# A change to a kernel

A Trainium2 kernel in raw Bass. Each change is traced through the code before it is run; then its result is given, and at the end why.

## The inputs

From the reference program:

~~~python
kernel_name = 'mk_perceiver_d1_seqx_r2_258c3a'
~~~

The reference program's inputs, by name, type and shape:

~~~text
x: float32 [16, 64, 512]
ctx_1024: float32 [16, 1601, 512]
mask_BxSxS2_ik1: int32 [16, 64, 1601]
L0_xattn_gamma: float32 [512]
L0_xattn_beta: float32 [512]
L0_attn_W_qkv: float32 [1536, 512]
L0_attn_W_out: float32 [512, 512]
L0_ffn_router_w: float32 [8, 512]
L0_ffn_expert_w1: float32 [8, 2048, 512]
L0_ffn_expert_w2: float32 [8, 512, 2048]
~~~

## The kernel

This version passes the check below. Parts that the changes do not touch are left out, as marked.

~~~python
from contextlib import ExitStack
import concourse.bass as bass
from concourse import mybir
ALU = mybir.AluOpType
ACT = mybir.ActivationFunctionType
AX = mybir.AxisListType
F32 = mybir.dt.float32
F32R = mybir.dt.float32r
I32 = mybir.dt.int32
P = 128
BATCH, SEQ, D = 16, 64, 512
T = 1601
TILES = BATCH * SEQ // P
KC = D // P
BLK = 512
CHUNKS = -(-T // P)
T_REST = T - (CHUNKS - 1) * P
NBLK = -(-T // BLK)
EXPERTS, FFN = 8, 2048
FB = FFN // BLK
FC = FFN // P
WB, WBLK = 2 * FB, KC * BLK
TOP_K = 2
TOKENS = TILES * P
SLOTS = (TOP_K * TOKENS + EXPERTS * (P - 1)) // P
ROOM = TOKENS // P
PLACES = EXPERTS * ROOM + 1
SCALE = float(D) ** -0.5
EPS = 1e-5
MASKED = -9000000000000000.0
LIMIT = 2.0 ** 53
HUGE = 3.0e38
GUESS = float(0x5F3759DF)
NEWTON = 3
C_ID, C_TRI, C_ONE, C_ME, C_SPARE, C_EXP = 0, P, 2 * P, 3 * P, 3 * P + 1, 3 * P + 2
C_ROOM = C_EXP + EXPERTS
C_SLOT = C_ROOM + EXPERTS
C_END = C_SLOT + SLOTS * EXPERTS
FILLS_BLK = [2 * KC] * (NBLK - 1) + [2]
FIRST_FILL = [1 + sum(FILLS_BLK[:n]) for n in range(NBLK)]
QK_FILLS = 1 + sum(FILLS_BLK)
P_FILLS = -(-CHUNKS // 4)
FILLS = QK_FILLS + P_FILLS
BANKS = 3
def by_act(r):
    return r % 3 != 2
def upto(r, act):
    return sum(by_act(x) == act for x in range(r + 1))
def count_at(j, r, n_qk, n_all, n_r):
    if isinstance(j, int) and j == -1:
        return n_r
    if isinstance(j, int) and j == TILES - 1:
        return n_all * j + n_r
    return j * n_all + (n_qk + n_r)
def filled_at(j, r):
    return count_at(j, r, QK_FILLS, FILLS, r + 1)
def copied_at(j, r):
    act = by_act(r)
    return act, count_at(j, r, upto(QK_FILLS - 1, act), upto(FILLS - 1, act), upto(r, act))
def bank_before(j, r):
    last = isinstance(j, int) and j == TILES - 1
    if r >= BANKS and not (last and r < QK_FILLS + BANKS):
        return j, r - BANKS
    if isinstance(j, int) and j == -1:
        return None
    top = QK_FILLS if isinstance(j, int) and j == 0 else FILLS
    return j - 1, max(x for x in range(top) if x % BANKS == r % BANKS)
class Steps:
    def __init__(self, engine, semaphore):
        self.engine, self.semaphore, self.before, self.n = engine, semaphore, 0, 0
    def then_next(self, instruction):
        instruction.then_inc(self.semaphore, 1)
        self.n += 1
        self.engine.wait_ge(self.semaphore, self.before + self.n)
    def enter(self, turn, per_turn):
        self.start = self.before + self.n
        self.before, self.n, self.per_turn = turn * per_turn + self.start, 0, per_turn
    def leave(self, turns):
        assert self.n == self.per_turn, self.n
        self.before, self.n = self.start + turns * self.per_turn, 0
def build(nc, x, ctx_in, mask, gamma, beta, w_qkv, w_out, w_router, w1, w2, consts, acc):
    tokens_x = nc.dram_tensor("tokens_x", (TOKENS + P, D), F32, kind="Internal").ap()
    slots_m = nc.dram_tensor("slots_m", (PLACES * P, 2), F32, kind="Internal").ap()
    with ExitStack() as stack:
        def sb(name, shape, dt=F32):
            return stack.enter_context(nc.sbuf_tensor(name, shape, dt))
        def sem(name):
            return stack.enter_context(nc.semaphore(name))
        res = sb("res", [P, TILES * D])
        cst = sb("cst", [P, C_END])
        small = sb("small", [P, 64])
        route = sb("route", [P, 1100])
        zeros = sb("zeros", [P, D])
        nobody = sb("nobody", [P, PLACES, 2])
        with nc.sbuf_tensor("arena", [P, 44358], F32) as arena:
            pass
        with nc.sbuf_tensor("before_w", [P, 13312], F32), nc.sbuf_tensor("w_raw_space", [P, WB, WBLK], F32) as w_raw_space:
            pass
        low_space = sb("low_space", [P, 12288], F32R)
        rows_space = sb("rows_space", [P, 2 * D])
        w_low = sb("w_low", [P, WB, WBLK], F32R)
        h_parts = sb("h_parts", [P, 2, FC, P], F32R)
        hid = sb("hid", [P, FFN])
        yb_space = sb("yb_space", [P, 2 * D])
        sb("gap", [P, 384])
        mid_space = sb("mid_space", [P, 6144], F32R)
        def view(at, *dims):
            n = 1
            for d in dims:
                n *= d
            a = arena[:, at:at + n]
            if len(dims) == 2:
                a = a.rearrange("p (a b) -> p a b", a=dims[0])
            if len(dims) == 3:
                a = a.rearrange("p (a b c) -> p a b c", a=dims[0], b=dims[1])
            return a
        ident = cst[:, C_ID:C_ID + P]
        before_me = cst[:, C_TRI:C_TRI + P]
        ones = cst[:, C_ONE:C_ONE + P]
        me = cst[:, C_ME:C_ME + 1]
        spare = cst[:, C_SPARE:C_SPARE + 1]
        expert_no = cst[:, C_EXP:C_EXP + EXPERTS]
        room_at = cst[:, C_ROOM:C_ROOM + EXPERTS]
        slot_no = cst[:, C_SLOT:C_END].rearrange("p (s e) -> p s e", e=EXPERTS)
        ctxb = [view(i * 2 * CHUNKS * D, 2, CHUNKS, D) for i in range(2)]
        ctxT = [view(26624 + i * 4096, 2, KC, BLK) for i in range(2)]
        mask_sb = arena[:, 34816:34816 + T].bitcast(I32)
        bound = arena[:, 36418:36418 + T]
        prob = arena[:, 38020:38020 + T]
        probT = view(39622, CHUNKS, P)
        xqT = [view(41286 + i * D, KC, P) for i in range(2)]
        xq = arena[:, 42310:42310 + D]
        att = arena[:, 42822:42822 + D]
        gam = arena[:, 43334:43334 + D]
        bet = arena[:, 43846:43846 + D]
        wqkv_sb = view(0, 3, KC, D)
        wo_sb = view(6144, KC, D)
        rw_sb = view(12288, KC, EXPERTS)
        SELF = 29696
        xn = [arena[:, SELF + i * D:SELF + (i + 1) * D] for i in range(2)]
        xnT = [view(SELF + (2 + i) * D, KC, P) for i in range(2)]
        qT = [view(SELF + (4 + i) * D, KC, P) for i in range(2)]
        kT = [view(SELF + (6 + i) * D, KC, P) for i in range(2)]
        vv = [arena[:, SELF + (8 + i) * D:SELF + (9 + i) * D] for i in range(2)]
        xr = [arena[:, SELF + (10 + i) * D:SELF + (11 + i) * D] for i in range(2)]
        cT = view(SELF + 12 * D, KC, P)
        xrT = view(SELF + 13 * D, KC, P)
        pr = [arena[:, SELF + 14 * D + i * P:SELF + 14 * D + (i + 1) * P] for i in range(2)]
        prT = arena[:, SELF + 14 * D + 2 * P:SELF + 14 * D + 3 * P]
        xg = [rows_space[:, i * D:(i + 1) * D] for i in range(2)]
        yb = [yb_space[:, i * D:(i + 1) * D] for i in range(2)]
        def flat(tensor, at_):
            return tensor[:, at_:at_ + WBLK]
        w_raw = [w_raw_space[:, b, :] for b in range(WB)]
        w_high = ([flat(low_space, 8192 + b * WBLK) for b in range(2)] + [flat(mid_space, b * WBLK) for b in range(3)]
# ... lines 156 to 163 left out
        def rt(*dims):
            n = dims[0] * (dims[1] if len(dims) == 2 else 1)
            a = route[:, at[0]:at[0] + n]
            at[0] += n
            return a.rearrange("p (a b) -> p a b", a=dims[0]) if len(dims) == 2 else a
        logit, logit2, tmp, rank = rt(EXPERTS), rt(EXPERTS), rt(EXPERTS), rt(EXPERTS)
        pick = [[rt(EXPERTS) for _ in range(TOP_K)] for _ in range(2)]
# ... lines 171 to 179 left out
        lots, ends = rt(EXPERTS), rt(EXPERTS + 1)
        past, before_f, weighed = rt(SLOTS, EXPERTS), rt(SLOTS), rt(SLOTS, EXPERTS)
        taken, slot_f = rt(SLOTS), rt(SLOTS)
        slot_e, slot_at = rt(SLOTS).bitcast(I32), rt(SLOTS).bitcast(I32)
        ps = stack.enter_context(nc.psum_tensor("ps", [P, 8 * BLK], F32))
        def bank(i, n=1):
            return ps[:, i * BLK:(i + n) * BLK]
        x_in, x_rest_in, cst_in, gb_in = sem("x_in"), sem("x_rest_in"), sem("cst_in"), sem("gb_in")
        ctx_here = [[sem(f"ctx_here{i}_{b}") for b in range(NBLK)] for i in range(2)]
        mask_in = sem("mask_in")
        a_own, v_own, p_own = sem("a_own"), sem("v_own"), sem("p_own")
        xq_ready = sem("xq_ready")
        filled = sem("filled")
        copied = {True: sem("copied_by_act"), False: sem("copied_by_dve")}
        scored = sem("scored")
        bound_ready = sem("bound_ready")
        masked = sem("masked")
        negtop_ready = sem("negtop_ready")
        exp_done = sem("exp_done")
# ... lines 199 to 231 left out
        block = stack.enter_context(nc.Block())
        def load_block(eng, e, b):
            w, n = (w1, b) if b < FB else (w2, b - FB)
            eng.dma_start(w_raw[b], w[bass.ds(e, 1), :, n * WBLK:(n + 1) * WBLK].rearrange("o p n -> p (o n)")
                          ).then_inc(raw_here[b], 16)
        def tile_of(j):
            return res[:, bass.ds(j * D, D)]
        def carry_waits(dve):
            dve.memset(small[:, 20:21], 0.0)
        def carry_pool_waits(pool, own):
            pool.wait_ge(p_own, own.before + own.n)
            pool.tensor_tensor(small[:, 22:23], small[:, 21:22], small[:, 21:22], ALU.add).then_inc(p_own, 1)
            own.n += 1
        def place(eng, j, p, par, r):
            o = bank(NBLK + r % BANKS)
            copy = eng.copy if by_act(r) else eng.tensor_copy
            if r == 0:
                return eng.mul(xqT[par], o.rearrange("p (k t) -> p k t", k=KC), SCALE)
            if r >= QK_FILLS:
                c = 4 * (r - QK_FILLS)
                if r < QK_FILLS + 2 and not (isinstance(j, int) and j == 0):
                    eng.wait_ge(pv_block, j * NBLK)
                if c + 4 <= CHUNKS:
                    return copy(probT[:, c:c + 4, :], o.rearrange("p (c q) -> p c q", c=4))
                return copy(probT[0:T_REST, c, :], o[0:T_REST, 0:P])
            blk = max(b for b in range(NBLK) if FIRST_FILL[b] <= r)
            n = r - FIRST_FILL[blk]
            if n < 2 and not (isinstance(p, int) and p == 0 and blk < 2):
                eng.wait_ge(scored, p * NBLK + (blk - 1))
            if blk < NBLK - 1:
                return copy(ctxT[blk % 2][:, n // KC, n % KC, :], o)
            return copy(ctxT[blk % 2][:, n, :, 0:T_REST], o.rearrange("p (k t) -> p k t", k=KC)[:, :, 0:T_REST])
        @block.sync
        def _(sp):
            def load_ctx(p, h, par):
                for blk in range(NBLK):
                    if not (isinstance(p, int) and p < 2):
                        sp.wait_ge(pv_block, p * NBLK + (blk + 1 - 2 * NBLK))
                    for b in range(2):
                        src = ctx_in[bass.ds(2 * p + b, 1), :, :]
                        if blk < NBLK - 1:
                            sp.dma_start(ctxb[par][:, b, 4 * blk:4 * blk + 4, :],
                                         src[:, blk * BLK:(blk + 1) * BLK, :].rearrange("o (c p) d -> p (o c) d", p=P)
                                         ).then_inc(ctx_here[par][blk], 16)
                        else:
                            sp.dma_start(ctxb[par][0:T_REST, b, CHUNKS - 1, :],
                                         src[:, (CHUNKS - 1) * P:T, :].rearrange("o p d -> p (o d)")
                                         ).then_inc(ctx_here[par][blk], 16)
            def load_mask(p):
                sp.dma_start(mask_sb, mask[bass.ds(p * P, P), :]).then_inc(mask_in, 16)
            sp.dma_start(res[:, 0:D], x[0:P, :]).then_inc(x_in, 16)
            sp.dma_start(cst[:], consts).then_inc(cst_in, 16)
            load_ctx(0, 0, 0)
            sp.dma_start(res[:, D:].rearrange("p (t d) -> p t d", d=D),
                         x[P:, :].rearrange("(t p) d -> p t d", p=P)).then_inc(x_rest_in, 16)
            load_mask(0)
            sp.dma_start(gam, gamma.partition_broadcast(P)).then_inc(gb_in, 16)
            sp.dma_start(bet, beta.partition_broadcast(P)).then_inc(gb_in, 16)
            load_ctx(1, 0, 1)
            sp.wait_ge(bound_ready, 1)
            load_mask(1)
            with sp.Fori(1, TILES // 2) as h:
                for par in range(2):
                    p = h * 2 + par
                    sp.wait_ge(bound_ready, p)
                    load_mask(p)
                    load_ctx(p, h, par)
            sp.wait_ge(pv_block, NBLK * (TILES - 1))
            sp.dma_start(wqkv_sb, w_qkv.rearrange("p (j k h) -> p j k h", j=3, k=KC)).then_inc(w_in, 16)
            sp.dma_start(wo_sb, w_out.rearrange("p (k h) -> p k h", k=KC)).then_inc(w_in, 16)
            sp.dma_start(rw_sb, w_router.rearrange("p (k e) -> p k e", k=KC)).then_inc(w_in, 16)
            sp.wait_ge(zero_set, 2)
            sp.dma_start(slots_m.rearrange("(s p) d -> p s d", p=P), nobody[:]).then_inc(zero_out, 16)
            sp.dma_start(tokens_x[TOKENS:TOKENS + P, :], zeros[:]).then_inc(zero_out, 16)
            sp.dma_start(acc[TOKENS:TOKENS + P, :], zeros[:]).then_inc(acc_set, 16)
            sp.wait_ge(pv_block, NBLK * TILES)
            for b in range(WB):
                load_block(sp, 0, b)
            with sp.Fori(0, TILES // 2) as h:
                for par in range(2):
                    t = h * 2 + par
                    sp.wait_ge(res2, t + 1)
                    sp.dma_start(acc[bass.ds(t * P, P), :], tile_of(t)).then_inc(acc_set, 16)
                    sp.wait_ge(xn2_ready, t + 1)
                    sp.dma_start(tokens_x[bass.ds(t * P, P), :], xr[par]).then_inc(x_out[par], 16)
            sp.wait_ge(acc_set, 16 * (TILES + 1))
            sp.wait_ge(added[0], 16 * ((SLOTS + 1) // 2))
            sp.wait_ge(added[1], 16 * (SLOTS // 2))
        @block.gpsimd
        def _(pool):
            own = Steps(pool, p_own)
            def bounds(p):
                pool.wait_ge(mask_in, p * 16 + 16)
                if not (isinstance(p, int) and p == 0):
                    pool.wait_ge(masked, p * 2)
                carry_pool_waits(pool, own)
                pool.tensor_scalar(bound, mask_sb, 0, MASKED - LIMIT, ALU.is_equal, ALU.mult).then_inc(bound_ready, 1)
            def residual(j):
                pool.wait_ge(att_ready, j + 1)
                own.then_next(pool.tensor_tensor(att, att, gam, ALU.mult))
                own.then_next(pool.tensor_tensor(att, att, bet, ALU.add))
                pool.tensor_tensor(tile_of(j), tile_of(j), att, ALU.add).then_inc(res1, 1)
# ... lines 334 to 362 left out
            def fetch(i, h, par):
                row = 0 if isinstance(i, int) and i == 0 else pool.value_load(
                    slot_at[0:1, bass.ds(i, 1)], min_val=0, max_val=(PLACES - 1) * P)
                if not (isinstance(i, int) and i < 2):
                    pool.wait_ge(added[par], h * 16)
                    pool.wait_ge(x_turned, i - 1)
                pool.dma_start(gm[par], slots_m[bass.ds(row, P), :]).then_inc(m_here[par], 16)
                pool.wait_ge(m_here[par], h * 16 + 16)
                carry_pool_waits(pool, own)
# ... lines 372 to 390 left out
            pool.wait_ge(acc_set, 16 * (TILES + 1))
            with pool.Fori(0, SLOTS // 2 - 1) as h:
                own.enter(h, 4)
                for par in range(2):
# ... lines 395 to 403 left out
        def _(pe):
            tp = [bank(NBLK + n) for n in range(BANKS)]
            att_ps = bank(7)
            def open_fill(j, r):
                if (prev := bank_before(j, r)) is not None:
                    act, n = copied_at(*prev)
                    pe.wait_ge(copied[act], n)
                return tp[r % BANKS]
            def scores(p, par, j, blk):
                n = min(BLK, T - blk * BLK)
                last = FIRST_FILL[blk] + FILLS_BLK[blk] - 1
                for r in (last - 1, last):
                    act, count = copied_at(j, r)
                    pe.wait_ge(copied[act], count)
                if blk == 0 and not (isinstance(p, int) and p == 0):
                    pe.wait_ge(masked, p * 2)
                for k in range(KC):
                    for b in range(2):
                        mm = pe.matmul(ps[64 * b:64 * b + 64, blk * BLK:blk * BLK + n],
                                       xqT[par][:, k, 64 * b:64 * b + 64], ctxT[blk % 2][:, b, k, 0:n],
                                       start=(k == 0), stop=(k == KC - 1))
                mm.then_inc(scored, 1)
            def qk(p, h, par, j):
                pe.wait_ge(xq_ready, p + 1)
                o = open_fill(j, 0)
                for k in range(KC):
                    mm = pe.transpose(o[:, k * P:(k + 1) * P], xq[:, k * P:(k + 1) * P], ident)
                mm.then_inc(filled, 1)
                for blk in range(NBLK):
                    pe.wait_ge(ctx_here[par][blk], h * 32 + 32)
                    r = FIRST_FILL[blk]
                    for b in range(2):
                        if blk < NBLK - 1:
                            for k in range(KC):
                                o = open_fill(j, r)
                                for c in range(4):
                                    mm = pe.transpose(o[:, c * P:(c + 1) * P],
                                                      ctxb[par][:, b, 4 * blk + c, k * P:(k + 1) * P], ident)
                                mm.then_inc(filled, 1)
                                r += 1
                        else:
                            o = open_fill(j, r)
                            for k in range(KC):
                                mm = pe.transpose(o[:, k * P:k * P + T_REST],
                                                  ctxb[par][0:T_REST, b, CHUNKS - 1, k * P:(k + 1) * P],
                                                  ident[0:T_REST, 0:T_REST])
                            mm.then_inc(filled, 1)
                            r += 1
                    if blk:
                        scores(p, par, j, blk - 1)
                scores(p, par, j, NBLK - 1)
            def pv(j, par):
                pe.wait_ge(exp_done, j + 1)
                for n in range(P_FILLS):
                    o = open_fill(j, QK_FILLS + n)
                    for c in range(4 * n, min(4 * n + 4, CHUNKS)):
                        m = P if c < CHUNKS - 1 else T_REST
                        mm = pe.transpose(o[0:m, (c % 4) * P:(c % 4 + 1) * P], prob[:, c * P:c * P + m], ident)
                    mm.then_inc(filled, 1)
                if not (isinstance(j, int) and j == 0):
                    pe.wait_ge(att_read, j)
                for c in range(CHUNKS):
                    m = P if c < CHUNKS - 1 else T_REST
                    if c % 4 == 0:
                        act, count = copied_at(j, QK_FILLS + c // 4)
                        pe.wait_ge(copied[act], count)
                    for b in range(2):
                        mm = pe.matmul(att_ps[64 * b:64 * b + 64, :], probT[0:m, c, 64 * b:64 * b + 64],
                                       ctxb[par][0:m, b, c, :], start=(c == 0), stop=(c == CHUNKS - 1))
                    if c % 4 == 3 or c == CHUNKS - 1:
                        mm.then_inc(pv_block, 1)
            pe.wait_ge(cst_in, 16)
            qk(0, 0, 0, -1)
            qk(1, 0, 1, 0)
            pv(0, 0)
            with pe.Fori(0, TILES // 2 - 1) as h:
                for par in range(2):
                    j = h * 2 + (1 + par)
                    qk(j + 1, h + 1, par, j)
                    pv(j, 1 - par)
            pv(TILES - 1, 1)
            S, TB, QB, KB, VB, MB, CB, OB = (bank(n) for n in range(8))
            def turn_first(j, par):
                pe.wait_ge(xn_ready, j + 1)
                for k in range(KC):
                    mm = pe.transpose(TB[:, k * P:(k + 1) * P], xn[par][:, k * P:(k + 1) * P], ident)
                mm.then_inc(t1_done, 1)
            def project(j, par, which, dst, copied_out, done, hcs=range(KC)):
                if 0 in hcs:
                    pe.wait_ge(t1_copied, j + 1)
                    if not isinstance(j, int) or j >= 1:
                        pe.wait_ge(copied_out, j)
                for hc in hcs:
# ... lines 497 to 499 left out
                if KC - 1 in hcs:
                    mm.then_inc(done, 1)
            def values(j, par):
                if not isinstance(j, int) or j >= 1:
                    pe.wait_ge(v_copied, j)
                for k in range(KC):
                    mm = pe.matmul(VB, xnT[par][:, k, :], wqkv_sb[:, 2, k, :], start=(k == 0), stop=(k == KC - 1))
                mm.then_inc(v_done, 1)
            def own_scores(j, par):
                pe.wait_ge(q_copied, j + 1)
                pe.wait_ge(k_copied, j + 1)
                if not isinstance(j, int) or j >= 1:
                    pe.wait_ge(e_done, j)
                if not isinstance(j, int) or j >= 3:
# ... lines 514 to 517 left out
            def turn_probs(j, par):
                pe.wait_ge(pr_ready, j + 1)
                pe.transpose(MB[:, 0:P], pr[par], ident).then_inc(pt_done, 1)
            def weigh(j, par):
                pe.wait_ge(pt_copied, j + 1)
# ... lines 523 to 529 left out
            def project_out(j):
                pe.wait_ge(ct_copied, j + 1)
                if not isinstance(j, int) or j >= 1:
                    pe.wait_ge(res2, j)
                for hc in range(KC):
                    mm = pe.matmul(OB, cT[:, hc, :], wo_sb[:, hc, :], start=(hc == 0), stop=(hc == KC - 1))
                mm.then_inc(o_done, 1)
            def turn_second(j, par, first):
                pe.wait_ge(xn2_ready, j + 1)
                pe.wait_ge(t1_copied, first)
                for k in range(KC):
                    mm = pe.transpose(TB[:, k * P:(k + 1) * P], xr[par][:, k * P:(k + 1) * P], ident)
                mm.then_inc(t2_done, 1)
            def router(j):
                pe.wait_ge(t2_copied, j + 1)
                for k in range(KC):
                    mm = pe.matmul(MB[:, P:P + EXPERTS], xrT[:, k, :], rw_sb[:, k, :],
                                   start=(k == 0), stop=(k == KC - 1))
                mm.then_inc(r_done, 1)
            def ranks(j, par):
                pe.wait_ge(picked, j + 1)
                pe.matmul(S[:, P:P + EXPERTS], before_me, both[par], start=True, stop=False)
                pe.matmul(S[:, P:P + EXPERTS], ones, cum[par], start=False, stop=True).then_inc(rank_done, 1)
# ... lines 553 to 592 left out
            UB, HB, YB, XB = [bank(0), bank(1), bank(2)], [bank(3), bank(4)], [bank(5), bank(6)], bank(7)
            def turn_x(i, h, par):
                pe.wait_ge(x_here[par], h * 16 + 16)
                if not isinstance(i, int) or i >= 1:
                    pe.wait_ge(x_ready, i)
                for k in range(KC):
                    mm = pe.transpose(XB[:, k * P:(k + 1) * P], xg[par][:, k * P:(k + 1) * P], ident)
                mm.then_inc(x_turned, 1)
            def product(out, rows, b, k, start, stop):
                high, low = w_high[b][:, k * BLK:(k + 1) * BLK], w_low[:, b, k * BLK:(k + 1) * BLK]
                pe.matmul(out, rows[0], high, start=start, stop=False)
                pe.matmul(out, rows[0], low, start=False, stop=False)
                return pe.matmul(out, rows[1], high, start=False, stop=stop)
            def up(i, e, par, f):
                pe.wait_ge(w_ready, e * WB + (f + 1))
                if not (isinstance(i, int) and i == 0 and f < 3):
                    pe.wait_ge(gelu_done, i * FB + (f - 2))
                for k in range(KC):
                    mm = product(UB[f % 3], [part[:, k, :] for part in xT_parts[par]], f, k, k == 0, k == KC - 1)
                mm.then_inc(up_done, 1)
            def turn_h(i, f):
                pe.wait_ge(gelu_done, i * FB + (f + 1))
                if not (isinstance(i, int) and i == 0 and f < 2):
                    pe.wait_ge(h_ready, i * FB + (f - 1))
                for c in range(4):
                    mm = pe.transpose(HB[f % 2][:, c * P:(c + 1) * P], hid[:, f * BLK + c * P:f * BLK + (c + 1) * P], ident)
                mm.then_inc(h_turned, 1)
            def down(i, e, par, f):
                pe.wait_ge(h_ready, i * FB + (f + 1))
                pe.wait_ge(w_ready, e * WB + (FB + f + 1))
                for c in range(4):
                    mm = product(YB[par], [h_parts[:, part, 4 * f + c, :] for part in range(2)], FB + f, c,
                                 f == 0 and c == 0, f == FB - 1 and c == 3)
                mm.then_inc(down_done, 1)
            def slot(i, h, par, last=False):
                e = 0 if isinstance(i, int) and i == 0 else pe.value_load(
                    slot_e[0:1, bass.ds(i, 1)], min_val=0, max_val=EXPERTS - 1)
# ... lines 630 to 655 left out
        def _(act):
            def copy_out(j, p, par, r):
                act.wait_ge(filled, filled_at(j, r))
                place(act, j, p, par, r).then_inc(copied[True], 1)
            def qk_copies(j, p, par):
                for r in range(QK_FILLS):
                    if by_act(r):
                        copy_out(j, p, par, r)
            def exps(j, par):
                act.wait_ge(negtop_ready, j + 1)
                nc.scalar.activation(prob, prob, ACT.Exp, bias=negtop[:, par:par + 1], scale=1.0,
                                     accum_out=rowsum[:, par:par + 1]).then_inc(exp_done, 1)
            def p_copies(j):
                for r in range(QK_FILLS, FILLS):
                    if by_act(r):
                        copy_out(j, j, 0, r)
# ... lines 672 to 684 left out
            def copy_t1(j, par):
                act.wait_ge(t1_done, j + 1)
                if not isinstance(j, int) or j >= 2:
                    act.wait_ge(v_done, j - 1)
                act.copy(xnT[par], bank(1).rearrange("p (k t) -> p k t", k=KC)).then_inc(t1_copied, 1)
            def copy_qkv(j, par):
                for n, (done, copied_out, dst) in enumerate(((q_done, q_copied, qT), (k_done, k_copied, kT),
                                                             (v_done, v_copied, vv))):
                    act.wait_ge(done, j + 1)
                    if not isinstance(j, int) or j >= 2:
                        act.wait_ge(s_done if n < 2 else ct_done, j - 1)
                    src = bank(2 + n)
                    if n < 2:
                        src = src.rearrange("p (k t) -> p k t", k=KC)
                    act.copy(dst[par], src).then_inc(copied_out, 1)
            def own_exps(j, par):
                act.wait_ge(top_ready, j + 1)
# ... lines 702 to 707 left out
            def gate_exp(j, par):
                act.wait_ge(picked, j + 1)
                nc.scalar.activation(ratio[par], ratio[par], ACT.Exp).then_inc(ratio_ready, 1)
# ... lines 711 to 733 left out
            def split_high(e, b):
                act.wait_ge(raw_here[b], e * 16 + 16)
                act.copy(w_high[b], w_raw[b]).then_inc(w_high_ready, 1)
            def expert(i):
                return act.value_load(slot_e[0:1, bass.ds(i, 1)], min_val=0, max_val=EXPERTS - 1)
            def gelu(i, f):
                act.wait_ge(up_done, i * FB + (f + 1))
                if not (isinstance(i, int) and i == 0):
                    act.wait_ge(h_turned, i * FB + (f - FB + 1))
                nc.scalar.activation(hid[:, f * BLK:(f + 1) * BLK], bank(f % 3), ACT.Gelu).then_inc(gelu_done, 1)
            def high_h(i, f):
                act.wait_ge(h_turned, i * FB + (f + 1))
                if not (isinstance(i, int) and i == 0):
                    act.wait_ge(down_done, i * FB + (f - FB + 1))
                act.copy(h_parts[:, 0, 4 * f:4 * f + 4, :], bank(3 + f % 2).rearrange("p (c t) -> p c t", c=4)
                         ).then_inc(h_high_ready, 1)
            def high_x(i, par):
                act.wait_ge(x_turned, i + 1)
                act.copy(xT_parts[par][0], bank(7).rearrange("p (k t) -> p k t", k=KC)).then_inc(x_high_ready, 1)
            def slot(i, par, last=False):
                static = isinstance(i, int)
                e = 0 if static and i == 0 else expert(i)
                first = None if static and i == 0 else (e > expert(i - 1))
                after = None if last else expert(i + 1)
                def if_first(b):
                    if first is None:
                        split_high(e, b)
                    else:
                        with act.If(first):
                            split_high(e, b)
# ... lines 764 to 813 left out
        def _(dve):
            own = Steps(dve, v_own)
            def rsqrt_start(v, variance):
                own.then_next(dve.tensor_scalar(v, variance, EPS, None, ALU.add))
                own.then_next(dve.tensor_scalar(rstd.bitcast(I32), v.bitcast(I32), -0.5, GUESS, ALU.mult, ALU.add))
            def rsqrt_step(v):
                own.then_next(dve.scalar_tensor_tensor(out=half, in0=rstd, scalar=rstd, in1=v,
                                                       op0=ALU.mult, op1=ALU.mult))
                own.then_next(dve.tensor_scalar(half, half, -0.5, 1.5, ALU.mult, ALU.add))
                own.then_next(dve.tensor_tensor(rstd, rstd, half, ALU.mult))
            def moments(src):
                carry_waits(dve)
                own.then_next(dve.bn_stats(stats, src))
                carry_waits(dve)
                own.then_next(dve.bn_aggr(mv, stats))
            NORM = 2 + 2 + 3 * NEWTON
            def normalize(dst, src):
                moments(src)
                rsqrt_start(var, mv[:, 1:2])
                for _ in range(NEWTON):
                    rsqrt_step(var)
                return dve.tensor_scalar(dst, src, mv[:, 0:1], rstd, ALU.subtract, ALU.mult)
            def queries(p):
                if not isinstance(p, int) or p >= 1:
                    dve.wait_ge(filled, filled_at(p - 2 if not isinstance(p, int) or p > 1 else -1, 0))
                normalize(xq, tile_of(p)).then_inc(xq_ready, 1)
            def softmax(j, par):
                dve.wait_ge(bound_ready, j + 1)
                if not isinstance(j, int) or j >= 1:
                    dve.wait_ge(filled, filled_at(j - 1, FILLS - 1))
                for n, (a, b) in enumerate(((0, 2 * BLK), (2 * BLK, T))):
                    dve.wait_ge(scored, j * NBLK + (2 * n + 2))
                    dve.scalar_tensor_tensor(out=prob[:, a:b], in0=bound[:, a:b], scalar=LIMIT, in1=ps[:, a:b],
                                             op0=ALU.add, op1=ALU.min).then_inc(masked, 1)
                dve.wait_ge(masked, j * 2 + 2)
                own.then_next(dve.tensor_reduce(top, prob, AX.X, ALU.max))
                dve.tensor_scalar(negtop[:, par:par + 1], top, -1.0, None, ALU.mult).then_inc(negtop_ready, 1)
            def attended(j, par):
                dve.wait_ge(pv_block, j * NBLK + NBLK)
                own.then_next(dve.reciprocal(inv, rowsum[:, par:par + 1]))
                if not isinstance(j, int) or j >= 1:
                    dve.wait_ge(res1, j)
                dve.tensor_scalar(att, bank(7), inv, None, ALU.mult).then_inc(att_read, 1)
                dve.wait_ge(att_read, j + 1)
            def attended_norm(part):
                if part == 0:
                    moments(att)
                if part == 1:
                    rsqrt_start(var, mv[:, 1:2])
                if 2 <= part < 2 + NEWTON:
                    rsqrt_step(var)
                if part == 2 + NEWTON:
                    dve.tensor_scalar(att, att, mv[:, 0:1], rstd, ALU.subtract, ALU.mult).then_inc(att_ready, 1)
            def copies(j, p, par, rs):
                for r in rs:
                    if not by_act(r):
                        dve.wait_ge(filled, filled_at(j, r))
                        place(dve, j, p, par, r).then_inc(copied[False], 1)
            dve.wait_ge(x_in, 16)
            queries(0)
# ... lines 874 to 876 left out
            dve.tensor_scalar(nobody[:, :, 1].bitcast(I32), nobody[:, :, 0], spare, None, ALU.add
                              ).then_inc(zero_set, 1)
            copies(-1, 0, 0, range(QK_FILLS))
            dve.wait_ge(x_rest_in, 16)
            queries(1)
            softmax(0, 0)
            copies(0, 1, 1, range(FILLS))
            with dve.Fori(0, TILES // 2 - 1) as h:
                own.enter(h, 2 * (NORM + 1 + 1 + NORM))
                for par in range(2):
                    j = h * 2 + (1 + par)
                    queries(j + 1)
                    softmax(j, 1 - par)
                    copies(j, j + 1, par, range(4))
                    attended(j - 1, par)
                    for part in range(3 + NEWTON):
                        copies(j, j + 1, par, range(4 + 3 * part, 7 + 3 * part))
                        attended_norm(part)
                    copies(j, j + 1, par, range(4 + 3 * (3 + NEWTON), FILLS))
                own.leave(TILES // 2 - 1)
            softmax(TILES - 1, 1)
            copies(TILES - 1, TILES - 1, 1, range(QK_FILLS, FILLS))
            attended(TILES - 2, 0)
            for part in range(3 + NEWTON):
                attended_norm(part)
            for i in range(2):
                dve.memset(pr[i], 0.0).then_inc(pr_clear, 1)
            def first_norm(j, par):
                dve.wait_ge(res1, j + 1)
                if not isinstance(j, int) or j >= 2:
                    dve.wait_ge(t1_done, j - 1)
                normalize(xn[par], tile_of(j)).then_inc(xn_ready, 1)
            def tops(j, par):
                dve.wait_ge(s_done, j + 1)
                for b in range(2):
                    q = slice(64 * b, 64 * b + 64)
                    own.then_next(dve.tensor_reduce(top[q, :], bank(0)[q, 64 * b:64 * b + 64], AX.X, ALU.max))
                dve.tensor_scalar(negtop[:, par:par + 1], top, -SCALE, None, ALU.mult).then_inc(top_ready, 1)
            def probs(j, par):
                dve.wait_ge(e_done, j + 1)
                own.then_next(dve.reciprocal(inv, rowsum[:, par:par + 1]))
                dve.tensor_scalar(pr[par], pr[par], inv, None, ALU.mult).then_inc(pr_ready, 1)
            def copy_pt(j):
                dve.wait_ge(pt_done, j + 1)
                if not isinstance(j, int) or j >= 1:
                    dve.wait_ge(ct_done, j)
                dve.tensor_copy(prT, bank(5)[:, 0:P]).then_inc(pt_copied, 1)
            def copy_ct(j):
                dve.wait_ge(ct_done, j + 1)
                if not isinstance(j, int) or j >= 1:
                    dve.wait_ge(o_done, j)
                dve.tensor_copy(cT, bank(6).rearrange("p (k t) -> p k t", k=KC)).then_inc(ct_copied, 1)
            def copy_t2(j):
                dve.wait_ge(t2_done, j + 1)
                if not isinstance(j, int) or j >= 1:
                    dve.wait_ge(r_done, j)
                dve.tensor_copy(xrT, bank(1).rearrange("p (k t) -> p k t", k=KC)).then_inc(t2_copied, 1)
# ... lines 934 to 950 left out
            FIRST_STEPS = 1 + 5 * TOP_K + 1 + 2
# ... lines 952 to 966 left out
            SECOND_STEPS = 1 + 4 * TOP_K + 3
# ... lines 968 to 1007 left out
            def split_low(e, b):
                dve.wait_ge(w_high_ready, e * WB + (b + 1))
                dve.tensor_tensor(w_low[:, b, :], w_raw[b], w_high[b].bitcast(F32), ALU.subtract).then_inc(w_ready, 1)
            def low_x(i, par):
                dve.wait_ge(x_high_ready, i + 1)
                dve.tensor_tensor(xT_parts[par][1], bank(7).rearrange("p (k t) -> p k t", k=KC),
                                  xT_parts[par][0].bitcast(F32), ALU.subtract).then_inc(x_ready, 1)
# ... lines 1015 to 1034 left out
            own.then_next(dve.tensor_tensor(slot_f, slot_f, taken, ALU.subtract))
            dve.tensor_scalar(slot_at, slot_f, float(PLACES - 1), float(P), ALU.min, ALU.mult).then_inc(slot_ready, 1)
            def low_h(i, f):
                dve.wait_ge(h_high_ready, i * FB + (f + 1))
                chunks = slice(4 * f, 4 * f + 4)
                dve.tensor_tensor(h_parts[:, 1, chunks, :], bank(3 + f % 2).rearrange("p (c t) -> p c t", c=4),
                                  h_parts[:, 0, chunks, :].bitcast(F32), ALU.subtract).then_inc(h_ready, 1)
            def copy_y(i, h, par):
                dve.wait_ge(down_done, i * FB + FB)
                if not isinstance(i, int) or i >= 2:
                    dve.wait_ge(added[par], h * 16)
                dve.wait_ge(m_here[par], h * 16 + 16)
                dve.tensor_scalar(yb[par], bank(5 + par), gm[par][:, 0:1], None, ALU.mult).then_inc(y_ready, 1)
            def expert(i):
                return dve.value_load(slot_e[0:1, bass.ds(i, 1)], min_val=0, max_val=EXPERTS - 1)
            def slot(i, h, par, last=False):
                static = isinstance(i, int)
                e = 0 if static and i == 0 else expert(i)
# ... lines 1053 to 1062 left out
                def if_after(*blocks):
                    if not last:
                        with dve.If(after > e):
                            for b in blocks:
                                split_low(after, b)
# ... lines 1068 to 1083 left out
            slot(1, 0, 1)
            with dve.Fori(1, SLOTS // 2) as h:
                for par in range(2):
                    slot(h * 2 + par, h, par)
            slot(SLOTS - 1, SLOTS // 2, 0, last=True)
def kernel(x, ctx_1024, mask_BxSxS2_ik1, L0_xattn_gamma, L0_xattn_beta, L0_attn_W_qkv, L0_attn_W_out,
           L0_ffn_router_w, L0_ffn_expert_w1, L0_ffn_expert_w2):
    import numpy as np
    import concourse.bacc as bacc
    from concourse.bass_utils import run_bass_kernel_spmd
    c = np.zeros((P, C_END), np.float32)
    c[:, C_ID:C_ID + P] = np.eye(P)
    c[:, C_TRI:C_TRI + P] = np.triu(np.ones((P, P)), 1)
    c[:, C_ONE:C_ONE + P] = 1.0
    c[:, C_ME] = np.arange(P)
    c[:, C_SPARE] = TOKENS + np.arange(P)
    c[:, C_EXP:C_ROOM] = np.arange(EXPERTS)
    c[:, C_ROOM:C_SLOT] = np.arange(EXPERTS) * TOKENS
    c[:, C_SLOT:C_END] = np.repeat(np.arange(SLOTS), EXPERTS)
    a = {
        "x": np.asarray(x).reshape(TILES * P, D),
        "ctx": np.asarray(ctx_1024),
        "mask": np.asarray(mask_BxSxS2_ik1).reshape(TILES * P, T),
        "gamma": np.asarray(L0_xattn_gamma),
        "beta": np.asarray(L0_xattn_beta),
        "w_qkv": np.asarray(L0_attn_W_qkv).reshape(D, 3, KC, P).transpose(3, 1, 2, 0).reshape(P, -1),
        "w_out": np.asarray(L0_attn_W_out).reshape(D, KC, P).transpose(2, 1, 0).reshape(P, -1),
        "w_router": np.asarray(L0_ffn_router_w).reshape(EXPERTS, KC, P).transpose(2, 1, 0).reshape(P, -1),
        "w1": np.asarray(L0_ffn_expert_w1).reshape(EXPERTS, FB, BLK, KC, P).transpose(0, 4, 1, 3, 2)
        .reshape(EXPERTS, P, -1),
        "w2": np.asarray(L0_ffn_expert_w2).reshape(EXPERTS, D, FC, P).transpose(0, 3, 2, 1).reshape(EXPERTS, P, -1),
        "consts": c,
    }
    a = {f"in_{k}": np.ascontiguousarray(v) for k, v in a.items()}
    nc = bacc.Bacc("TRN2", target_bir_lowering=False, num_devices=1)
    args = [nc.dram_tensor(k, v.shape, mybir.dt.from_np(v.dtype), kind="ExternalInput").ap() for k, v in a.items()]
    out = nc.dram_tensor("out_0", (TOKENS + P, D), F32, kind="ExternalOutput").ap()
    build(nc, *args, out)
    r = run_bass_kernel_spmd(nc, [a], core_ids=[0])
    return np.asarray(r.results[0]["out_0"])[:TOKENS].reshape(BATCH, SEQ, D)
~~~

## The check

Each version is built for the chip and then run in the instruction-level simulator with its race detector on. The run must end, and the outputs must be finite and agree with the reference within bounds. A version can fail by a data race, a semaphore race, a deadlock, NaN or inf, wrong values, a read of memory that it has not written, or a refusal by the build. The simulator fills memory that was never written with NaN and refuses most reads of bytes that still belong to an earlier tile.

## Change 1, to the kernel above

~~~diff
--- before.py
+++ after.py
@@ -36,9 +36,11 @@
 C_ROOM = C_EXP + EXPERTS
 C_SLOT = C_ROOM + EXPERTS
 C_END = C_SLOT + SLOTS * EXPERTS
-FILLS_BLK = [2 * KC] * (NBLK - 1) + [2]
-FIRST_FILL = [1 + sum(FILLS_BLK[:n]) for n in range(NBLK)]
-QK_FILLS = 1 + sum(FILLS_BLK)
+LOADED_TURNED = 2
+TURN_ORDER = [NBLK - 1] + list(range(LOADED_TURNED, NBLK - 1))
+FILLS_BLK = {b: 2 * KC if b < NBLK - 1 else 2 for b in TURN_ORDER}
+FIRST_FILL = {b: 1 + sum(FILLS_BLK[c] for c in TURN_ORDER[:n]) for n, b in enumerate(TURN_ORDER)}
+QK_FILLS = 1 + sum(FILLS_BLK.values())
 P_FILLS = -(-CHUNKS // 4)
 FILLS = QK_FILLS + P_FILLS
 BANKS = 3
@@ -78,7 +80,7 @@
     def leave(self, turns):
         assert self.n == self.per_turn, self.n
         self.before, self.n = self.start + turns * self.per_turn, 0
-def build(nc, x, ctx_in, mask, gamma, beta, w_qkv, w_out, w_router, w1, w2, consts, acc):
+def build(nc, x, ctx_in, ctx_turned, mask, gamma, beta, w_qkv, w_out, w_router, w1, w2, consts, acc):
     tokens_x = nc.dram_tensor("tokens_x", (TOKENS + P, D), F32, kind="Internal").ap()
     slots_m = nc.dram_tensor("slots_m", (PLACES * P, 2), F32, kind="Internal").ap()
     with ExitStack() as stack:
@@ -92,7 +94,7 @@
         route = sb("route", [P, 1100])
         zeros = sb("zeros", [P, D])
         nobody = sb("nobody", [P, PLACES, 2])
-        with nc.sbuf_tensor("arena", [P, 44358], F32) as arena:
+        with nc.sbuf_tensor("arena", [P, 44358 + 2 * KC * T_REST], F32) as arena:
             pass
         with nc.sbuf_tensor("before_w", [P, 13312], F32), nc.sbuf_tensor("w_raw_space", [P, WB, WBLK], F32) as w_raw_space:
             pass
@@ -124,6 +126,7 @@
         slot_no = cst[:, C_SLOT:C_END].rearrange("p (s e) -> p s e", e=EXPERTS)
         ctxb = [view(i * 2 * CHUNKS * D, 2, CHUNKS, D) for i in range(2)]
         ctxT = [view(26624 + i * 4096, 2, KC, BLK) for i in range(2)]
+        ctxT_rest = view(44358, 2, KC, T_REST)
         mask_sb = arena[:, 34816:34816 + T].bitcast(I32)
         bound = arena[:, 36418:36418 + T]
         prob = arena[:, 38020:38020 + T]
@@ -186,6 +189,7 @@
             return ps[:, i * BLK:(i + n) * BLK]
         x_in, x_rest_in, cst_in, gb_in = sem("x_in"), sem("x_rest_in"), sem("cst_in"), sem("gb_in")
         ctx_here = [[sem(f"ctx_here{i}_{b}") for b in range(NBLK)] for i in range(2)]
+        ctxT_here = [sem(f"ctxT_here{b}") for b in range(LOADED_TURNED)]
         mask_in = sem("mask_in")
         a_own, v_own, p_own = sem("a_own"), sem("v_own"), sem("p_own")
         xq_ready = sem("xq_ready")
@@ -254,17 +258,19 @@
                 if c + 4 <= CHUNKS:
                     return copy(probT[:, c:c + 4, :], o.rearrange("p (c q) -> p c q", c=4))
                 return copy(probT[0:T_REST, c, :], o[0:T_REST, 0:P])
-            blk = max(b for b in range(NBLK) if FIRST_FILL[b] <= r)
+            blk = max(TURN_ORDER, key=lambda b: FIRST_FILL[b] if FIRST_FILL[b] <= r else -1)
             n = r - FIRST_FILL[blk]
-            if n < 2 and not (isinstance(p, int) and p == 0 and blk < 2):
+            if blk == NBLK - 1:
+                if n == 0 and not (isinstance(p, int) and p == 0):
+                    eng.wait_ge(scored, p * NBLK)
+                return copy(ctxT_rest[:, n, :, :], o.rearrange("p (k t) -> p k t", k=KC)[:, :, 0:T_REST])
+            if n < 2:
                 eng.wait_ge(scored, p * NBLK + (blk - 1))
-            if blk < NBLK - 1:
-                return copy(ctxT[blk % 2][:, n // KC, n % KC, :], o)
-            return copy(ctxT[blk % 2][:, n, :, 0:T_REST], o.rearrange("p (k t) -> p k t", k=KC)[:, :, 0:T_REST])
+            return copy(ctxT[blk % 2][:, n // KC, n % KC, :], o)
         @block.sync
         def _(sp):
-            def load_ctx(p, h, par):
-                for blk in range(NBLK):
+            def load_ctx(p, par, blks=range(NBLK)):
+                for blk in blks:
                     if not (isinstance(p, int) and p < 2):
                         sp.wait_ge(pv_block, p * NBLK + (blk + 1 - 2 * NBLK))
                     for b in range(2):
@@ -277,25 +283,42 @@
                             sp.dma_start(ctxb[par][0:T_REST, b, CHUNKS - 1, :],
                                          src[:, (CHUNKS - 1) * P:T, :].rearrange("o p d -> p (o d)")
                                          ).then_inc(ctx_here[par][blk], 16)
+            def load_turned(p, blk):
+                if not (isinstance(p, int) and p == 0):
+                    sp.wait_ge(scored, p * NBLK + ((NBLK - 1 if blk == 0 else 2) - NBLK))
+                for b in range(2):
+                    sp.dma_start(ctxT[blk][:, b, :, :],
+                                 ctx_turned[bass.ds(2 * p + b, 1), :, LOADED_TURNED - 1 - blk, :, :]
+                                 .rearrange("o p k n -> p (o k) n")).then_inc(ctxT_here[blk], 16)
             def load_mask(p):
                 sp.dma_start(mask_sb, mask[bass.ds(p * P, P), :]).then_inc(mask_in, 16)
             sp.dma_start(res[:, 0:D], x[0:P, :]).then_inc(x_in, 16)
             sp.dma_start(cst[:], consts).then_inc(cst_in, 16)
-            load_ctx(0, 0, 0)
+            load_ctx(0, 0, [NBLK - 1])
+            load_turned(0, 0)
+            load_mask(0)
+            load_ctx(0, 0, [2])
+            load_turned(0, 1)
             sp.dma_start(res[:, D:].rearrange("p (t d) -> p t d", d=D),
                          x[P:, :].rearrange("(t p) d -> p t d", p=P)).then_inc(x_rest_in, 16)
-            load_mask(0)
+            load_ctx(1, 1, [NBLK - 1])
+            load_turned(1, 1)
+            load_turned(1, 0)
+            load_ctx(1, 1, [2])
             sp.dma_start(gam, gamma.partition_broadcast(P)).then_inc(gb_in, 16)
             sp.dma_start(bet, beta.partition_broadcast(P)).then_inc(gb_in, 16)
-            load_ctx(1, 0, 1)
+            load_ctx(0, 0, [0, 1])
             sp.wait_ge(bound_ready, 1)
             load_mask(1)
+            load_ctx(1, 1, [0, 1])
             with sp.Fori(1, TILES // 2) as h:
                 for par in range(2):
                     p = h * 2 + par
+                    load_turned(p, 1)
+                    load_turned(p, 0)
                     sp.wait_ge(bound_ready, p)
                     load_mask(p)
-                    load_ctx(p, h, par)
+                    load_ctx(p, par)
             sp.wait_ge(pv_block, NBLK * (TILES - 1))
             sp.dma_start(wqkv_sb, w_qkv.rearrange("p (j k h) -> p j k h", j=3, k=KC)).then_inc(w_in, 16)
             sp.dma_start(wo_sb, w_out.rearrange("p (k h) -> p k h", k=KC)).then_inc(w_in, 16)
@@ -411,16 +434,20 @@
                 return tp[r % BANKS]
             def scores(p, par, j, blk):
                 n = min(BLK, T - blk * BLK)
-                last = FIRST_FILL[blk] + FILLS_BLK[blk] - 1
-                for r in (last - 1, last):
-                    act, count = copied_at(j, r)
-                    pe.wait_ge(copied[act], count)
+                if blk < LOADED_TURNED:
+                    pe.wait_ge(ctxT_here[blk], p * 32 + 32)
+                else:
+                    last = FIRST_FILL[blk] + FILLS_BLK[blk] - 1
+                    for r in range(last - BANKS + 1, last + 1):
+                        act, count = copied_at(j, r)
+                        pe.wait_ge(copied[act], count)
                 if blk == 0 and not (isinstance(p, int) and p == 0):
                     pe.wait_ge(masked, p * 2)
                 for k in range(KC):
                     for b in range(2):
                         mm = pe.matmul(ps[64 * b:64 * b + 64, blk * BLK:blk * BLK + n],
-                                       xqT[par][:, k, 64 * b:64 * b + 64], ctxT[blk % 2][:, b, k, 0:n],
+                                       xqT[par][:, k, 64 * b:64 * b + 64],
+                                       ctxT[blk % 2][:, b, k, :] if blk < NBLK - 1 else ctxT_rest[:, b, k, :],
                                        start=(k == 0), stop=(k == KC - 1))
                 mm.then_inc(scored, 1)
             def qk(p, h, par, j):
@@ -429,30 +456,33 @@
                 for k in range(KC):
                     mm = pe.transpose(o[:, k * P:(k + 1) * P], xq[:, k * P:(k + 1) * P], ident)
                 mm.then_inc(filled, 1)
+                turn_ctx(h, par, j, NBLK - 1)
                 for blk in range(NBLK):
-                    pe.wait_ge(ctx_here[par][blk], h * 32 + 32)
-                    r = FIRST_FILL[blk]
-                    for b in range(2):
+                    if blk == 0:
+                        act, count = copied_at(j, 0)
+                        pe.wait_ge(copied[act], count)
+                    scores(p, par, j, blk)
+                    if blk + 2 < NBLK - 1:
+                        turn_ctx(h, par, j, blk + 2)
+            def turn_ctx(h, par, j, blk):
+                pe.wait_ge(ctx_here[par][blk], h * 32 + 32)
+                r = FIRST_FILL[blk]
+                for b in range(2):
+                    for k in range(KC):
+                        if blk < NBLK - 1 or k == 0:
+                            o = open_fill(j, r)
                         if blk < NBLK - 1:
-                            for k in range(KC):
-                                o = open_fill(j, r)
-                                for c in range(4):
-                                    mm = pe.transpose(o[:, c * P:(c + 1) * P],
-                                                      ctxb[par][:, b, 4 * blk + c, k * P:(k + 1) * P], ident)
-                                mm.then_inc(filled, 1)
-                                r += 1
+                            for c in range(4):
+                                mm = pe.transpose(o[:, c * P:(c + 1) * P],
+                                                  ctxb[par][:, b, 4 * blk + c, k * P:(k + 1) * P], ident)
                         else:
-                            o = open_fill(j, r)
-                            for k in range(KC):
-                                mm = pe.transpose(o[:, k * P:k * P + T_REST],
-                                                  ctxb[par][0:T_REST, b, CHUNKS - 1, k * P:(k + 1) * P],
-                                                  ident[0:T_REST, 0:T_REST])
+                            mm = pe.transpose(o[:, k * P:k * P + T_REST],
+                                              ctxb[par][0:T_REST, b, CHUNKS - 1, k * P:(k + 1) * P],
+                                              ident[0:T_REST, 0:T_REST])
+                        if blk < NBLK - 1 or k == KC - 1:
                             mm.then_inc(filled, 1)
                             r += 1
-                    if blk:
-                        scores(p, par, j, blk - 1)
-                scores(p, par, j, NBLK - 1)
-            def pv(j, par):
+            def pv(j, h, par):
                 pe.wait_ge(exp_done, j + 1)
                 for n in range(P_FILLS):
                     o = open_fill(j, QK_FILLS + n)
@@ -467,6 +497,8 @@
                     if c % 4 == 0:
                         act, count = copied_at(j, QK_FILLS + c // 4)
                         pe.wait_ge(copied[act], count)
+                    if c % 4 == 0 and c // 4 < LOADED_TURNED:
+                        pe.wait_ge(ctx_here[par][c // 4], h * 32 + 32)
                     for b in range(2):
                         mm = pe.matmul(att_ps[64 * b:64 * b + 64, :], probT[0:m, c, 64 * b:64 * b + 64],
                                        ctxb[par][0:m, b, c, :], start=(c == 0), stop=(c == CHUNKS - 1))
@@ -475,13 +507,13 @@
             pe.wait_ge(cst_in, 16)
             qk(0, 0, 0, -1)
             qk(1, 0, 1, 0)
-            pv(0, 0)
+            pv(0, 0, 0)
             with pe.Fori(0, TILES // 2 - 1) as h:
                 for par in range(2):
                     j = h * 2 + (1 + par)
                     qk(j + 1, h + 1, par, j)
-                    pv(j, 1 - par)
-            pv(TILES - 1, 1)
+                    pv(j, h + par, 1 - par)
+            pv(TILES - 1, TILES // 2 - 1, 1)
             S, TB, QB, KB, VB, MB, CB, OB = (bank(n) for n in range(8))
             def turn_first(j, par):
                 pe.wait_ge(xn_ready, j + 1)
@@ -890,7 +922,7 @@
                     copies(j, j + 1, par, range(4))
                     attended(j - 1, par)
                     for part in range(3 + NEWTON):
-                        copies(j, j + 1, par, range(4 + 3 * part, 7 + 3 * part))
+                        copies(j, j + 1, par, range(4 + 3 * part, min(7 + 3 * part, FILLS)))
                         attended_norm(part)
                     copies(j, j + 1, par, range(4 + 3 * (3 + NEWTON), FILLS))
                 own.leave(TILES // 2 - 1)
@@ -1103,6 +1135,8 @@
     a = {
         "x": np.asarray(x).reshape(TILES * P, D),
         "ctx": np.asarray(ctx_1024),
+        "ctx_turned": np.asarray(ctx_1024)[:, :LOADED_TURNED * BLK, :].reshape(BATCH, LOADED_TURNED, BLK, KC, P)
+        .transpose(0, 4, 1, 3, 2)[:, :, ::-1],
         "mask": np.asarray(mask_BxSxS2_ik1).reshape(TILES * P, T),
         "gamma": np.asarray(L0_xattn_gamma),
         "beta": np.asarray(L0_xattn_beta),
~~~

### Trace

1. Hunks in order.
- Constants: `TURN_ORDER = [3, 2]`, `FILLS_BLK`/`FIRST_FILL` become dicts, and `QK_FILLS`/`FILLS` shrink.
- `build` gains `ctx_turned`. The arena grows by `2*KC*T_REST` words, and `ctxT_rest` sits at 44358.
- New semaphores `ctxT_here[0..1]`.
- `place`: block lookup, waits and destinations.
- SP: `load_ctx` takes a block list, `load_turned` is new, and the prologue and loop are reordered.
- PE: `scores` waits and operand; `qk` is reordered with `turn_ctx`; `pv` takes `h` and waits on `ctx_here`.
- DVE: part ranges are clipped by `min(..., FILLS)`. Host: array `ctx_turned`.

2. Numbers. T=1601, CHUNKS=13, T_REST=65, NBLK=4, TILES=8. `FILLS_BLK={3:2, 2:8}`, `FIRST_FILL={3:1, 2:3}`, QK_FILLS=11, P_FILLS=4, FILLS=15. The ACT takes 8 of the first 11 fills and 10 of 15; the DVE takes 3 and 5.

3. Space. The arena is 44358+520=44878 words, 179512 B. Below it are res 4096, cst 586 (SLOTS=23), small 64, route 1100, zeros 512 and nobody 130: 6488 words, 25952 B. The sum is 205464 B against about 212992 B, so about 7.5 KB remain. The later overlay tensors end at arena word 43392, so `ctxT_rest` at 44358..44878 meets none of the printed ones.

4. Host layout. `reshape(16,2,512,4,128).transpose(0,4,1,3,2)` gives [batch, p, block, k, n], and `[:, :, ::-1]` reverses the blocks. `LOADED_TURNED - 1 - blk` picks index 1 for block 0, which holds block 0 after the reversal. The two reversals cancel. The feature is k*128+p, as `xqT` has it. Dict order x, ctx, ctx_turned, mask matches the signature. The source slice (1,128,4,512) rearranges to (128,4,512), the shape of `ctxT[blk][:, b, :, :]`.

5. Bank rotation. For j=-1, r<3 has no predecessor. For j=0, r=0,1,2 the predecessors are 9,10,8 of j=-1, from `range(QK_FILLS)`. For middle j they are 12,13,14 of j-1. For j=7, r=11,12,13 take 14,12,13 of j=6, and r=14 takes 11. `count_at(7)` is 7*15+r+1, which equals 11+7*15+(r+1-11). PE issue order in `qk` is r=0, then 1,2 (block 3), `scores(0)`, 3..10, `scores(1)`, `scores(2)`, `scores(3)`: monotone in r, as the counts need.

6. Are `scores` inputs written? Block 0 waits `copied_at(j, 0)` for `xqT` and `ctxT_here[0] >= 32p+32`. Block 1 waits its own semaphore. Block 2 waits r=8 (DVE), 9, 10 (ACT). Block 3 waits r=0,1,2, covering both halves. `turn_ctx(3)` fills 65 columns in each of four k groups, and `place` reads exactly `[:, :, 0:T_REST]`; no unwritten PSUM column is read. `blk` in `place` is 3 for r=1,2 and 2 for r>=3.

7. Does the DVE overwrite `ctxT_rest[:,1]` too early? The wait is only for `n == 0`, r=1, on the ACT; r=2 is the DVE's. On the DVE, `softmax(j)` precedes `copies(j, j+1, ...)` and waits `scored >= 4j+4 = 4p`, which includes `scores(3)` of tile p-1. It holds for p=1 (`softmax(0,0)` first) and for the loop.

8. Does the DVE overwrite `ctxT[0]` too early in block 2? `if n < 2` hits r=3 and r=4, both the ACT's. The DVE's first is r=5, with no `scored` wait of its own. It waits `filled_at(j, 5)`, incremented by a PE transpose issued after `scores(0)`. The Trainium skill's TensorE page says MATMULs start and complete in program order and that an increment on the last one is sound, and a transpose is a MATMUL. Hence fill 5 implies `scores(0)` has finished reading. The DMA write before it is ordered too, since PE waited `ctxT_here[0]`. The same property carries `mm.then_inc(scored, 1)` over its own eight matmuls.

9. `xqT[par]` rewritten at r=0 for p: the ACT waited `scored >= 4(p-1)` at r=1 of tile p-1, covering tile p-2. Closed.

10. `load_turned` reuse. For p=1, blk 1 waits `scored >= 2`: `scores(1)` of tile 0 is the only reader of `ctxT[1]`, as block 3 moved away. Blk 0 waits `scored >= 3`, past `scores(2)`, which had waited every copy into `ctxT[0]`. For p=2 the values are 6 and 7, for p=7 they are 26 and 27. Increments for p come only after PE passed the wait for p-1, so no semaphore race arises. Both DMAs of a tile must land for the full 32.

11. `ctx_here` in `pv`. Blocks 0 and 1 wait `h*32+32`. pv(0,0,0) waits 32. Loop h=0: j=1 uses h 0 parity 1, j=2 uses h 1 parity 0. h=2: j=5 gives 2, j=6 gives 3. Last: `pv(7, 3, 1)`. All equal j//2. Blocks 2 and 3 were waited in `qk`. The next load on the same buffer waits `pv_block >= 4(p-2)+blk+1`, after that read and after that wait.

12. Deadlock in the SP prologue? `load_turned(1,1)` and `(1,0)` block SP until `scored` 3. Tile 0 needs x, consts, ctx blocks 3 and 2, and both turned blocks: all issued earlier. The ACT at r=3 with p=0 waits `scored >= 1`, and `scores(0)` precedes `turn_ctx(2)` on PE. `load_ctx(0,0,[0,1])` comes before `pv(0)` needs it; `load_mask(0)` is earlier, so `softmax(0)` runs.

13. Deadlock in the loop? SP now waits `scored >= 4(p-1)+3` before mask p. Tile p-1's scores need mask p-2, ctx p-1 and DVE copies, all independent of mask p. `bounds(p)` already waits `masked >= 2p`, from `softmax(p-1)`, itself after `scored` 4p, so the Pool order gains no stronger edge. `qk(p)` first waits ctx block 3, whose load waits all of `pv(p-2)`; PE issues `pv(p-2)` before `qk(p)`.

14. DVE parts. The ranges are 4-7, 7-10, 10-13, 13-15, then range(16,15) and range(19,15), both empty; the tail range(22,15) is empty. Every fill is copied once, and the step count of `own` is unchanged. `probT` waits at r=11 (DVE) and 12 (ACT) put one on each engine. At j=7 the DVE waits `pv_block >= 28`, from `pv(6)`, whose need `att_read >= 6` is already met.

15. Phase end. `wqkv_sb` lies over `ctxb[0]`, last read by tile 6; `xn` over `ctxT[0]` follows `softmax(7)` on the DVE; `w_raw` waits `pv_block` 32. The ACT's interleaving is left out (not named further), yet neither `exps(j)` nor `qk_copies` for tile j+1 depends on the other through printed waits.

16. Forecast: no fault found. The riskiest new access is the DVE's r=5 copy into `ctxT[0]`, closed by `dve.wait_ge(filled, filled_at(j, r))` with PE's in-order completion. A pass is expected.

Verdict before the run: it passes the check (chance of passing: 86 in 100).

### Result

The version passed the check.

## Why change 1 passed

A near version failed with a data race:

~~~text
RaceCondition: Single-core race (core 0)
READ(arena) without proper synchronization with prior op WRITE(arena) which is DVE instruction #22, but this READ is only synchronized with DVE instructions through #21.
Prior Instruction I-3834 : DVE TensorCopy wait:S[filled]>=9 out=[dt.float32@arena_set+29184:[[44878, 128], [1, 512]]] in=[dt.float32@ps_set+3072:[[4096, 128], [1, 512]]]  update:S[copied_by_dve]++1
[cut]
~~~

From that version to this one:

~~~diff
--- before.py
+++ after.py
@@ -439,5 +439,5 @@
                 else:
                     last = FIRST_FILL[blk] + FILLS_BLK[blk] - 1
-                    for r in (last - 1, last):
+                    for r in range(last - BANKS + 1, last + 1):
                         act, count = copied_at(j, r)
                         pe.wait_ge(copied[act], count)
~~~

The easiest place to break is the guard of `scores(2)`. Block 2 owns fills 3 to 10, and `by_act(r)` gives the DVE every r with r % 3 == 2. The last two fills, 9 and 10, are both the ACT's, so `for r in (last - 1, last)` waits for no DVE copy. PE's newest DVE wait is then the one in `open_fill` for r=8, which covers only r=5.

The near version's message fits. `S[filled]>=9` is r=8 at j=-1. `ps_set+3072` is bank 6, that is 4 + 8 % 3. `arena_set+29184` is 26624 + 5*512, the sixth piece of `ctxT[0]` (b=1, k=1). The reader's id is not printed; likely it is the block-2 matmul of `scores`.

`range(last - BANKS + 1, last + 1)` waits r=8, 9 and 10, and three consecutive fills always include one of the DVE's.

The original block 1 (fills 9 to 16) also ended on two ACT fills. There `scores(1)` came after block 2 was turned, and `open_fill` of r=17 had waited for the copy of r=14. In the new order nothing opens a bank between `turn_ctx` of block 2 and `scores(2)`.

The rule, that the reader must be ordered after the copies of each copying engine, comes from the code and the message.

The trace in hindsight. Step 6 decided it: "Block 2 waits r=8 (DVE), 9, 10 (ACT)" is exactly the wait whose absence raced. The trace did not say that the pair 9, 10 alone would miss the DVE, and step 16 called the DVE's r=5 copy the riskiest access, while the near version broke at r=8.



The pass settles, for the simulator, the doubts on deadlock (12, 13) and on the reuse of the turned buffers (8, 10). Step 15 rested on the left-out ACT interleaving, and steps 12 and 13 assumed it too. Behaviour on a chip: not run.

To carry over. When copies rotate over two engines and a consumer waits only for the last few, check which engine each waited copy falls on. Do so again when a reorder removes later bank reuse that had covered the missing engine.
